# A change to a kernel

A Trainium2 kernel in raw Bass. Each change is traced through the code before it is run; then its result is given, and at the end why.

## The inputs

From the reference program:

~~~python
kernel_name = 'mk_lm_tower_d4_tok_ids512_r4_46eee4'
~~~

The reference program's inputs, by name, type and shape:

~~~text
x: int32 [2, 1024]
L0_tok_feature_table: float32 [121, 37]
L0_tok_special_embed: float32 [4, 128]
L0_tok_W1: float32 [37, 64]
L0_tok_b1: float32 [64]
L0_tok_W2: float32 [64, 128]
L0_tok_b2: float32 [128]
L0_attn_Wq: float32 [128, 128]
L0_attn_bq: float32 [128]
L0_attn_Wk: float32 [128, 128]
L0_attn_bk: float32 [128]
L0_attn_Wv: float32 [128, 128]
L0_attn_bv: float32 [128]
L0_ffn_fc1_w: float32 [512, 128]
L0_ffn_fc1_b: float32 [512]
L0_ffn_fc2_w: float32 [64, 512]
L0_ffn_fc2_b: float32 [64]
L1_attn_w_attn: float32 [128, 1544]
L1_attn_w_proj: float32 [512, 128]
L1_ffn_ln_g: float32 [128]
L1_ffn_ln_b: float32 [128]
L1_ffn_w_r: float32 [8, 128]
L1_ffn_b_r: float32 [8]
L1_ffn_W1: float32 [8, 128, 512]
L1_ffn_b1: float32 [8, 512]
L1_ffn_W2: float32 [8, 512, 128]
L1_ffn_b2: float32 [8, 128]
L2_attn_w_qkv: float32 [384, 128]
L2_attn_w_proj: float32 [128, 128]
L2_attn_b_proj: float32 [128]
L2_ffn_pos_w: float32 [128, 1, 3]
L2_ffn_pos_b: float32 [128]
L2_ffn_qkv_w: float32 [384, 128]
L2_ffn_qkv_b: float32 [384]
L2_ffn_wo_w: float32 [128, 128]
L2_ffn_wo_b: float32 [128]
L3_attn_Lambda_re: float32 [64]
L3_attn_Lambda_im: float32 [64]
L3_attn_B: float32 [64, 128, 2]
L3_attn_C: float32 [128, 64, 2]
L3_attn_D: float32 [128]
L3_attn_log_step: float32 [64]
L3_ffn_gate_w: float32 [128, 16]
L3_ffn_gate_b: float32 [16]
L3_ffn_shared_w1: float32 [128, 192]
L3_ffn_shared_b1: float32 [192]
L3_ffn_shared_w2: float32 [96, 128]
L3_ffn_shared_b2: float32 [128]
L3_ffn_shared_act: float32 [5]
L3_ffn_expert_w1: float32 [16, 128, 192]
L3_ffn_expert_b1: float32 [16, 192]
L3_ffn_expert_w2: float32 [16, 96, 128]
L3_ffn_expert_b2: float32 [16, 128]
L3_ffn_expert_act: float32 [16, 5]
~~~

## The kernel

This version passes the check below. Parts that the changes do not touch are left out, as marked.

~~~python
from contextlib import ExitStack
import numpy as np
import concourse.bass as bass
from concourse import mybir
F32 = mybir.dt.float32
I32 = mybir.dt.int32
ACT = mybir.ActivationFunctionType
ALU = mybir.AluOpType
AX = mybir.AxisListType
P = 128
D = 128
B = 2
S = 1024
# ... lines 14 to 19 left out
BANK = 512
# ... lines 21 to 76 left out
def layernorm(nc, m, name, src, dst, dstT, gain=None, shift=None, loaded=None, fetch=None, pad=None):
    with ExitStack() as ctx:
# ... lines 79 to 121 left out
        def _(pe):
            spin(pe, m, ps[:, 3, :], 8)
            for t in range(TILES):
                pe.wait_ge(normed, t + 1)
                ins = pe.transpose(ps[:, t // 4, (t % 4) * P:(t % 4 + 1) * P], dst[:, t, :], m.ident)
                if t % 4 == 3:
                    ins.then_inc(turned, 1)
                    if t < TILES - 4:
                        spin(pe, m, ps[:, 3, :], 1)
# ... lines 131 to 141 left out
def stage_l0_tables(nc, m, w):
    with ExitStack() as ctx:
# ... lines 144 to 161 left out
        ps_a, ps_e, ps_q, ps_k, ps_v, ps_s, ps_f, ps_t = (
# ... lines 163 to 218 left out
        def _(pe):
# ... lines 220 to 248 left out
            for b in range(B):
                pe.matmul(ps_s[0:VOC, b * VOC:(b + 1) * VOC], qT[:, :], kT[:, :], start=True, stop=False)
                ins = pe.matmul(ps_s[0:VOC, b * VOC:(b + 1) * VOC], m.one[0:VOC, 0:VOC], diag[:, b, :], start=False, stop=True)
# ... lines 252 to 267 left out
            pe.matmul(ps_s[:, :], m.interp, m.fc1T[:, :, :].rearrange("p c d -> p (c d)"), start=True, stop=True).then_inc(w1f_ready, 1)
# ... lines 269 to 281 left out
        def _(act):
# ... lines 283 to 313 left out
            for b in range(B):
                act.activation(prob[:, b, :], ps_s[0:VOC, b * VOC:(b + 1) * VOC], ACT.Exp, bias=nmx[:, b:b + 1],
# ... lines 316 to 321 left out
            act.activation(m.w1f[:, :], ps_s[:, :], ACT.Copy)
# ... lines 323 to 356 left out
        def _(dve):
# ... lines 358 to 410 left out
            dve.tensor_reduce(mx[:, :], ps_s[0:VOC, 0:B * VOC].rearrange("p (b v) -> p b v", b=B), AX.X, ALU.max).then_inc(max_step, 1)
# ... lines 412 to 438 left out
def stage_l0_ffn(nc, m, w):
    NP = N // 2
    with ExitStack() as ctx:
# ... lines 442 to 449 left out
        ps_s = ctx.enter_context(nc.psum_tensor("l0f_ps_s", [P, 2, BANK], F32))
        ps_h = ctx.enter_context(nc.psum_tensor("l0f_ps_h", [P, 2, BANK], F32))
        ps_c = ctx.enter_context(nc.psum_tensor("l0f_ps_c", [P, 2, BANK], F32))
        ps_o = ctx.enter_context(nc.psum_tensor("l0f_ps_o", [P, 2, BANK], F32))
# ... lines 454 to 462 left out
        turn_banks = [ps_h[:, 0, :], ps_h[:, 1, :], ps_s[:, 0, :], ps_s[:, 1, :]]
        block = ctx.enter_context(nc.Block())
        @block.tensor
        def _(pe):
# ... lines 467 to 474 left out
            for b in range(B):
                pe.matmul(ps_s[:, b, :], m.table_x[:, b, :], m.pairhot[:, b * BANK:(b + 1) * BANK], start=True,
# ... lines 477 to 485 left out
            pe.transpose(ps_s[:, 0, 0:ST], ssm.bbar[:, 0, :], m.ident[0:ST, 0:ST])
            pe.transpose(ps_s[:, 0, ST:P], ssm.bbar[:, 1, :], m.ident[0:ST, 0:ST]).then_inc(bbar_turned, 1)
# ... lines 488 to 498 left out
            for t in range(TILES):
# ... lines 500 to 503 left out
                out = ps_o[:, g % 2, (t % 4) * P:(t % 4 + 1) * P]
# ... lines 505 to 518 left out
        def _(act):
            for b in range(B):
                act.wait_ge(pairs_summed, b + 1)
                act.activation(sT[:, b * BANK:(b + 1) * BANK], ps_s[:, b, :], ACT.Copy).then_inc(pairs_copied, 1)
# ... lines 523 to 528 left out
            act.activation(ssm.w1[:, :], ps_s[:, 0, 0:P], ACT.Copy)
            act.activation(ssm.w2[:, 0:ST], ps_s[:, 0, ST:2 * ST], ACT.Copy)
            act.activation(ssm.w2[:, ST:P], ps_s[:, 0, 0:ST], ACT.Copy, scale=-1.0).then_inc(bbar_in, 1)
# ... lines 532 to 541 left out
        def _(dve):
# ... lines 543 to 608 left out
            for g in range(GROUPS):
                dve.wait_ge(out_ready, g + 1)
                dve.tensor_copy(m.h[:, 4 * g:4 * g + 4, :], ps_o[:, g % 2, :].rearrange("p (t d) -> p t d", t=4)).then_inc(out_done, 1)
# ... lines 612 to 713 left out
TH, TW = 8, 16
# ... lines 715 to 747 left out
def topk_attend(nc, m, r):
    SC = float(D) ** -0.5
    PAIR, FIRST, AHEAD = 2 * TH, 8, 4
    KEPT = 4
    nc.disable_value_cache = True
    with ExitStack() as ctx:
# ... lines 754 to 765 left out
        rden = sb("rden", [P, TH])
        accT, o, oT, out = sb("accT", [P, 2 * P]), sb("o", [P, D]), sb("oT", [P, D]), sb("out", [P, D])
        prime = sb("prime", [P, 1])
        ps_s = ctx.enter_context(nc.psum_tensor("ta_ps_s", [P, 2, S], F32))
        ps_t = ctx.enter_context(nc.psum_tensor("ta_ps_t", [P, S], F32))
        ps_o = ctx.enter_context(nc.psum_tensor("ta_ps_o", [P, BANK], F32))
        ps_p = ctx.enter_context(nc.psum_tensor("ta_ps_p", [P, BANK], F32))
        proj_ready, proj_done, q_in, v_in = sem("proj_ready"), sem("proj_done"), sem("q_in"), sem("v_in")
        late_ready, late_done, late_v_ready, late_v_done = sem("late_ready"), sem("late_done"), sem("late_v_ready"), sem("late_v_done")
        max_done = [sem("first_max"), sem("second_max")]
        s_ready, s_free, first_out, left_ready, left_exp, kept, turned, exT_in = (
            sem(x) for x in ("s_ready", "s_free", "first_out", "left_ready", "left_exp", "kept", "turned", "exT_in"))
        acc_out, acc_turned, accT_in, shifted, rden_ready = (
            sem(x) for x in ("acc_out", "acc_turned", "accT_in", "shifted", "rden_ready"))
        values_done, o_ready, o_turned, oT_in, out_ready, out_in, out_used = (
            sem(x) for x in ("values_done", "o_ready", "o_turned", "oT_in", "out_ready", "out_in", "out_used"))
        b_ready, b_in, conv_step, q_first, v_ready, v_done = (
            sem(x) for x in ("b_ready", "b_in", "conv_step", "q_first", "v_ready", "v_done"))
        block = ctx.enter_context(nc.Block())
        PAIRS = TILES // 2
        def place(eng, pair):
            at = Core()
            at.pair, at.item0, at.tile0 = pair, pair * PAIR, pair * 2
            at.key0 = [(pair + k) // (PAIRS // B) * S for k in range(2)]
            if not isinstance(pair, int):
                at.item0, at.tile0 = eng.snap(at.item0), eng.snap(at.tile0)
                if eng is nc.tensor:
                    at.key0 = [eng.snap(x) for x in at.key0]
            return at
        def steps(eng, step):
            for i in range(FIRST):
                step(place(eng, 0), i, False)
            with eng.Fori(0, PAIRS - 1) as pair:
                at = place(eng, pair)
                for i in range(FIRST, PAIR + FIRST):
                    step(at, i, False)
            for i in range(FIRST, PAIR + FIRST):
                step(place(eng, PAIRS - 1), i, True)
        def projected(seq, k):
            kind, grp, half = [(0, 0, 0), (1, 0, 0), (1, 0, 1), (0, 1, 0), (1, 1, 0), (1, 1, 1), (0, 0, 1), (0, 1, 1)][k]
            tokens = slice(seq * S + half * BANK, seq * S + (half + 1) * BANK)
            return kind, grp, tokens
        start_banks = [ps_t[:, 0:BANK], ps_t[:, BANK:2 * BANK], ps_o[:, :], ps_p[:, :]]
        @block.tensor
        def _(pe):
            def project(seq, k, bank):
                kind, grp, tokens = projected(seq, k)
                return pe.matmul(bank, r.wpad[:, kind, grp, :], r.xc[:, tokens], start=True, stop=True)
            def logits(at, i, begin=False):
                h, odd, n = i % TH, (i // TH) % 2, at.item0 + i
                grp = h // 4
                if begin:
                    pe.wait_ge(q_first, 1)
                elif h == 0:
                    pe.wait_ge(q_in, at.tile0 + (i // TH + 1))
                pe.wait_ge(s_free, n + 1)
                for half in range(2):
                    ins = pe.matmul(ps_s[:, i % 2, half * BANK:(half + 1) * BANK], qz[:, odd, h, :],
                                    kT[:, grp, bass.ds(at.key0[i // PAIR] + half * BANK, BANK)], start=True, stop=True)
                ins.then_inc(s_ready, 1)
            def step(at, i, last):
                h, n = i % TH, at.item0 + i
                if i < FIRST:
                    if i >= 1:
                        pe.wait_ge(late_done, i)
                    project(1, i, ps_p[:, :]).then_inc(late_ready, 1)
                if i >= TH and h == 2:
                    tile = at.tile0 + (i // TH - 1)
                    pe.wait_ge(acc_out, tile + 2)
                    pe.wait_ge(out_used, tile + 1)
                    for grp in range(2):
                        ins = pe.transpose(ps_p[:, grp * P:(grp + 1) * P], acc[:, grp, :], m.ident)
                    ins.then_inc(acc_turned, 1)
                if i >= TH and h == 5:
                    tile = at.tile0 + (i // TH - 1)
                    pe.wait_ge(o_ready, tile + 1)
                    pe.transpose(ps_p[:, 0:P], o[:, :], m.ident).then_inc(o_turned, 1)
                if i >= TH and h == 6:
                    tile = at.tile0 + (i // TH - 1)
                    pe.wait_ge(oT_in, tile + 1)
# ... lines 846 to 851 stand in the diff
                    for j in range(CH):
                        ins = pe.transpose(ps_t[:, j * P:(j + 1) * P], ex[:, i % 4, j * P:(j + 1) * P], m.ident)
                    ins.then_inc(turned, 1)
                if i < FIRST and i % 2 == 0:
                    if i >= 2:
                        pe.wait_ge(late_v_done, i // 2)
                    for k in range(2):
                        t, out = slice(S + (i + k) * P, S + (i + k + 1) * P), ps_o[:, (2 + k) * P:(3 + k) * P]
                        ins = pe.matmul(out, r.xc[:, t], m.wqkv3[:, 2, :], start=True, stop=True)
                    ins.then_inc(late_v_ready, 1)
                if i + AHEAD < PAIR or not last:
                    logits(at, i + AHEAD)
                if i < PAIR or not last:
                    if i % PAIR == 0:
                        pe.wait_ge(v_in, at.pair + (i // PAIR + 2))
                    if h % 4 == 3:
                        pe.wait_ge(exT_in, n + 1)
                        if h == 3:
                            pe.wait_ge(acc_out, at.tile0 + (i // TH + 1))
                        grp = h // 4
                        for j in range(CH):
                            for q in range(4):
                                ins = pe.matmul(ps_o[32 * q:32 * q + 2 * TW, grp * P:(grp + 1) * P], vseq[:, j, 4 * grp + q, :],
                                                exT[(i - 3 + q) % 8][:, j, :], start=(j == 0), stop=(j == CH - 1))
                    if h == TH - 1:
                        ins.then_inc(values_done, 1)
                if i == FIRST - 1:
                    pe.wait_ge(late_done, FIRST)
            def project_first(k):
                project(0, k, start_banks[k % 4]).then_inc(proj_ready, 1)
            for n in range(4):
                pe.matmul(ps_p[:, n:n + 1], r.brow[0:1, n // 2, n % 2, :], m.one[0:1, 0:1], start=True, stop=True)
            pe.matmul(ps_p[0:1, P:2 * P], r.bv[:, :], m.wo[:, :], start=True, stop=True).then_inc(b_ready, 1)
            spin(pe, m, ps_s[:, 0, 0:BANK], 4)
            pe.wait_ge(conv_step, 3)
            for k in range(3):
                project_first(k)
            pe.wait_ge(b_in, 2)
            project_first(3)
            pe.wait_ge(proj_done, 3)
            for i in range(2):
                logits(place(pe, 0), i, True)
            for k in range(4, 8):
                pe.wait_ge(proj_done, k - 3)
                project_first(k)
            pe.wait_ge(proj_done, 6)
            for t in range(CH):
                ins = pe.matmul(ps_t[:, t * P:(t + 1) * P], r.xc[:, t * P:(t + 1) * P], m.wqkv3[:, 2, :], start=True, stop=True)
            ins.then_inc(v_ready, 1)
            for i in range(2, AHEAD):
                logits(place(pe, 0), i, True)
            pe.wait_ge(q_in, 1)
            pe.wait_ge(v_done, 1)
            pe.wait_ge(proj_done, 8)
            pe.wait_ge(conv_step, 6)
            steps(pe, step)
        @block.scalar
        def _(act):
            def fetch_values(tile):
                act.activation(vseq[:, :, :, 0:TW + 1], r.v[:, bass.ds(tile, CH), :, :], ACT.Copy).then_inc(v_in, 1)
            def copy_projection(seq, k, bank):
                kind, grp, tokens = projected(seq, k)
                return act.activation((qT, kT)[kind][:, grp, tokens], bank, ACT.Identity, bias=r.bpad[:, kind, grp:grp + 1])
            def all_exp(at, i):
                act.wait_ge(shifted, at.item0 + (i + 1))
                act.wait_ge(first_out, at.item0 + (i + 1))
                act.nop(nofuse=True)
                act.activation(ex[:, i % 4, :], ps_s[:, i % 2, :], ACT.Exp, bias=ntop[:, i % 4:i % 4 + 1], scale=SC).then_inc(s_free, 1)
            def shift(at, i):
                act.wait_ge(max_done[0], at.item0 + (i + 1))
                act.activation(ntop[:, i % 4:i % 4 + 1], top[:, i % 2, 0, 0:1], ACT.Copy, scale=-SC).then_inc(shifted, 1)
            def turn(at, i):
                act.wait_ge(turned, at.item0 + (i + 1))
                act.activation(exT[i % 8].rearrange("p j q -> p (j q)"), ps_t[:, :], ACT.Copy).then_inc(exT_in, 1)
            def step(at, i, last):
                h, n = i % TH, at.item0 + i
                if i + 1 < PAIR or not last:
                    all_exp(at, i + 1)
                if i < PAIR or not last:
                    act.wait_ge(left_ready, n + 1)
                    act.activation(left[:, i % 4, :], left[:, i % 4, :], ACT.Exp, bias=ntop[:, i % 4:i % 4 + 1], scale=SC).then_inc(left_exp, 1)
                if i >= TH and h == 1:
                    act.wait_ge(values_done, at.tile0 + i // TH)
                    act.activation(acc[:, :, :].rearrange("p g q -> p (g q)"), ps_o[:, 0:2 * P], ACT.Copy).then_inc(acc_out, 1)
                if i >= TH and h == 2:
                    act.wait_ge(acc_turned, at.tile0 + i // TH)
                    act.activation(accT[:, :], ps_p[:, 0:2 * P], ACT.Copy).then_inc(accT_in, 1)
                if i >= TH and h == 5:
                    act.wait_ge(o_turned, at.tile0 + i // TH)
                    act.activation(oT[:, :], ps_p[:, 0:P], ACT.Copy).then_inc(oT_in, 1)
                if i >= TH and h == 6:
                    act.wait_ge(out_ready, at.tile0 + i // TH)
                    act.activation(out[:, :], ps_p[:, 0:P], ACT.Copy).then_inc(out_in, 1)
                if 1 <= i <= PAIR or (i > PAIR and not last):
                    turn(at, i - 1)
                if i + 2 < PAIR or not last:
                    shift(at, i + 2)
                if i < FIRST:
                    act.wait_ge(late_ready, i + 1)
                    copy_projection(1, i, ps_p[:, :]).then_inc(late_done, 1)
                if i < FIRST and i % 2 == 1:
                    act.wait_ge(late_v_ready, i // 2 + 1)
                    act.activation(r.v[:, CH + i - 1:CH + i + 1, :, 0:TW],
                                   ps_o[:, 2 * P:4 * P].rearrange("p (t h d) -> p t h d", t=2, h=TH), ACT.Copy).then_inc(late_v_done, 1)
                if i == FIRST - 1:
                    act.wait_ge(late_v_done, FIRST // 2)
                if i == PAIR and not last:
                    act.wait_ge(values_done, at.tile0 + 2)
# ... lines 960 to 962 left out
            act.sem_inc(s_free, 2)
# ... lines 964 to 983 left out
        def _(pool):
# ... lines 985 to 990 left out
            def step(at, i, last):
                if i < PAIR or not last:
# ... lines 993 to 995 left out
                if i >= TH and h == 3:
                    tile = at.tile0 + (i // TH - 1)
# ... lines 998 to 1001 left out
                if i >= TH and h == 7:
                    tile = at.tile0 + (i // TH - 1)
                    pool.wait_ge(out_in, tile + 1)
# ... lines 1005 to 1008 left out
                if i == FIRST - 1:
                    pool.wait_ge(late_done, FIRST)
# ... lines 1011 to 1020 left out
        def _(dve):
            def first_max(at, i):
                dve.wait_ge(s_ready, at.item0 + (i + 1))
                dve.nop(nofuse=True)
                dve.max(top[:, i % 2, 0, :], ps_s[:, i % 2, :]).then_inc(max_done[0], 1)
            def first_replace(at, i):
# ... lines 1027 to 1029 left out
                dve.match_replace(left[:, i % 4, :], top[:, i % 2, 0, :], ps_s[:, i % 2, :], -BIG).then_inc(first_out, 1)
# ... lines 1031 to 1038 left out
            def step(at, i, last):
                more, here = i + 1 < PAIR or not last, i < PAIR or not last
# ... lines 1041 to 1048 left out
                if i >= TH and i % TH == 3:
                    tile = at.tile0 + (i // TH - 1)
                    dve.wait_ge(accT_in, tile + 1)
                    dve.reciprocal(rden[:, :], accT[:, :].rearrange("p (h d) -> p h d", h=TH)[:, :, TW]).then_inc(rden_ready, 1)
            for b in range(B):
# ... lines 1054 to 1061 left out
                if b == 0:
                    dve.wait_ge(b_ready, 1)
                    dve.tensor_copy(r.bpad[:, :, :].rearrange("p a b -> p (a b)"), ps_p[:, 0:4]).then_inc(b_in, 1)
                    dve.tensor_tensor(r.wo_b[:, :], r.wo_b[:, :], ps_p[0:1, P:2 * P], ALU.add).then_inc(b_in, 1)
# ... lines 1066 to 1079 left out
def ssm_run(nc, m, r):
    JOBS = N // BANK
    with ExitStack() as ctx:
# ... lines 1083 to 1089 left out
        ps_o = ctx.enter_context(nc.psum_tensor("l3r_ps_o", [P, 2, BANK], F32))
# ... lines 1091 to 1094 left out
        def _(pe):
# ... lines 1096 to 1101 left out
            for j in range(JOBS):
# ... lines 1103 to 1108 left out
                for t in range(4):
                    c = slice(t * P, (t + 1) * P)
                    pe.matmul(ps_o[:, j % 2, c], u[:, j % 2, c], r.v1[:, :], start=True, stop=False)
                    pe.matmul(ps_o[:, j % 2, c], v[:, j % 2, c], r.v2[:, :], start=False, stop=False)
                    ins = pe.matmul(ps_o[:, j % 2, c], m.xnT[:, j * BANK + t * P:j * BANK + (t + 1) * P], r.dd[:, :], start=False, stop=True)
                ins.then_inc(out_ready, 1)
        @block.vector
        def _(dve):
            def add(j):
                dve.wait_ge(out_ready, j + 1)
                hh = m.h[:, 4 * j:4 * j + 4, :]
                dve.tensor_tensor(hh, hh, ps_o[:, j % 2, :].rearrange("p (t d) -> p t d", t=4), ALU.add).then_inc(out_used, 1)
# ... lines 1121 to 1214 left out
def l3_experts(nc, m, r, w):
# ... lines 1216 to 1220 left out
    with ExitStack() as ctx:
# ... lines 1222 to 1330 left out
        def _(pe):
# ... lines 1332 to 1391 left out
            for t in range(TILES):
                ins = pe.transpose(banks[t // 4][:, (t % 4) * P:(t % 4 + 1) * P], r.gates[:, t, :], m.ident)
                if t % 4 == 3:
                    ins.then_inc(gates_turned, 1)
                    spin(pe, m, ps_h[:, 3, :], 1)
# ... lines 1397 to 1510 left out
def slots(nc, m, r, name, E, blocks, scale=None, warm=0):
    with ExitStack() as ctx:
# ... lines 1513 to 1522 left out
        ps_t = ctx.enter_context(nc.psum_tensor(f"{name}_ps_t", [P, BANK], F32))
# ... lines 1524 to 1528 left out
        def _(pe):
# ... lines 1530 to 1532 left out
            spin(pe, m, ps_w, warm)
# ... lines 1534 to 1615 left out
def l1_norm(nc, m, r):
    with ExitStack() as ctx:
# ... lines 1618 to 1666 left out
        def _(pe):
            spin(pe, m, ps[:, 3, :], 8)
            for t in range(TILES):
                pe.wait_ge(normed, t + 1)
                ins = pe.transpose(ps[:, t // 4, (t % 4) * P:(t % 4 + 1) * P], r.hn[:, t, :], m.ident)
                if t % 4 == 3:
                    ins.then_inc(turned, 1)
                    if t < TILES - 4:
                        spin(pe, m, ps[:, 3, :], 1)
# ... lines 1676 to 1681 left out
def l1_experts_l2_attn(nc, m, r, w):
# ... lines 1683 to 1687 left out
    with ExitStack() as ctx:
# ... lines 1689 to 1691 left out
        at = [8 * 512 + N]
# ... lines 1693 to 1709 left out
        at[0] = 0
# ... lines 1711 to 1835 left out
        def _(pe):
# ... lines 1837 to 1917 left out
            spin(pe, m, ps[:, 4, :], 20)
# ... lines 1919 to 1933 left out
            spin(pe, m, ps[:, 7, :], 24)
            sums(0)
            spin(pe, m, ps[:, 7, :], 10)
# ... lines 1937 to 1943 left out
            spin(pe, m, ps[:, 7, :], 6)
            sums(3)
            outputs(1)
            spin(pe, m, ps[:, 7, :], 4)
# ... lines 1948 to 2154 left out
def spin(pe, m, bank, n):
    for _ in range(n):
        pe.matmul(bank[:, 0:256], m.ident, m.consts[:, 0:256], start=True, stop=True)
# ... lines 2158 to 2609 left out
    at, part = 0, {}
# ... lines 2611 to 2615 left out
    m.quarter, m.order, m.before, m.firsts = part["quarter"], part["order"], part["before"], part["firsts"]
# ... lines 2617 to 2685 left out
~~~

## The check

Each version is built for the chip and then run in the instruction-level simulator with its race detector on. The run must end, and the outputs must be finite and agree with the reference within bounds. A version can fail by a data race, a semaphore race, a deadlock, NaN or inf, wrong values, a read of memory that it has not written, or a refusal by the build. The simulator fills memory that was never written with NaN and refuses most reads of bytes that still belong to an earlier tile.

## Change 1, to the kernel above

~~~diff
--- before.py
+++ after.py
@@ -846,6 +846,9 @@
                     pe.matmul(ps_p[:, 0:P], oT[:, :], m.wo[:, :], start=True, stop=False)
                     pe.matmul(ps_p[:, 0:P], m.one[0:1, :], r.wo_b[:, :], start=False, stop=True).then_inc(out_ready, 1)
                 if i < PAIR or not last:
+                    if i % 4 != 3 and i + AHEAD < PAIR + FIRST:
+                        pe.wait_ge(s_free, n + 1)
+                        spin(pe, m, ps_s[:, i % 2, 0:BANK], 2)
                     if i >= 1:
                         pe.wait_ge(exT_in, at.item0 + i)
                     pe.wait_ge(kept, n + (KEPT + 1))
~~~

### Trace

1. The diff has one hunk, in the tensor queue's `step` of `topk_attend`. Before the transposes of `ex`, when `i % 4 != 3` and `i + AHEAD < PAIR + FIRST` (i < 20), it adds `pe.wait_ge(s_free, n + 1)` and `spin(pe, m, ps_s[:, i % 2, 0:BANK], 2)`. It touches semaphore `s_free` (waited on, not raised) and columns 0 to 255 of the first bank of one half of `ps_s`. No new tensor, tag or shape appears.

2. Operand legality. `spin` runs `pe.matmul(bank[:, 0:256], m.ident, m.consts[:, 0:256], start=True, stop=True)`. The output is 256 fp32 columns in one 2 KiB bank. `ps_s` is `[P, 2, S]` F32, four banks, so half 0 starts on a bank edge and half 1 two banks later. The setup already calls `spin(pe, m, ps_s[:, 0, 0:BANK], 4)` with the same operands, written before any logits are there. The operands are legal; what remains is what the target holds.

3. Can the new wait block? `act.sem_inc(s_free, 2)` supplies 2, and each `all_exp` adds 1. `logits` for item n waits for `s_free` at n + 1, meaning that exps up to item n - 2 are complete. At step i the queue has already issued `logits` through item n + 3: the setup issues 0 to 3, and step i issues i + 4 only after the transposes. The logits of n + 3 needed `s_free >= n + 4`. The added wait for n + 1 is therefore always met already. It adds no deadlock, and it orders nothing new either.

4. What does `ps_s[:, i % 2, :]` hold at the new spin? Step 0: `logits(place(pe, 0), 0, True)` wrote half 0. Item 2, from `for i in range(2, AHEAD)`, waited for `s_free >= 3` (the exp of item 0) and overwrote half 0. Item 3 did likewise in half 1. So at step 0 half 0 holds item 2's scores, not a finished item's.

5. Who still reads item 2? `first_max` waits on `s_ready` at 3, then runs `dve.max(top[:, i % 2, 0, :], ps_s[:, i % 2, :])`. `first_replace` reads the same half, and `all_exp` reads it with `act.activation(ex[:, i % 4, :], ps_s[:, i % 2, :], ACT.Exp, ...)`. All three readers use the full S columns, including 0 to 255.

6. Does something between the logits of item 2 and the spin make the tensor queue wait for these reads? The printed waits are `s_free >= 4` for item 3 (the exp of item 1), `q_in` 1, `v_done` 1, `proj_done` 8 and `conv_step` 6. In step 0 there is no `late_done` wait, and `i >= TH` is false. None of these is raised by item 2's max, replace or exp. The exp of item 2 would bring `s_free` to 5, whereas the spin asks for 1. `exT_in` and `kept` are waited on after the spin and cannot protect it.

7. Is the other direction ordered, with the spin before the readers? `s_ready` reaches 3 on the second matmul of item 2's logits, issued before the spin, and the spin raises nothing. `max` may start while the spin is writing. The Trainium skill's PSUM page says that a tensor write and a vector or scalar access to one bank and quadrant at the same time is a collision, which the hardware does not arbitrate.

8. A middle trip: with `at.item0` = 16 and i = 10, n = 26. Half 0 then holds item 28, issued in step 8 after `s_free >= 29`. The spin asks for 27. The release of item 28's scores is `s_free >= 31`, which comes only at `logits` of item 30, later in step 10. The offset is two items in every trip.

9. Last trip: `last` is true and the outer `if` admits only i < 16. At i = 14, n = 126, the half was last assigned at step 12, where `i + AHEAD < PAIR` is false, so it holds item 126, whose exp needs `s_free` 129. The added wait asks for 127. That wait does not guard item 126's exp either, though earlier steps have already failed.

10. Values: `start=True` replaces the first 256 scores with a product of constants. If this happens before `max` or exp reads, the attention is wrong. This is a consequence of the same overwrite; the access pair itself is unordered on every schedule and is met at item 2 first.

11. Forecast: the new wait protects the item two places behind the one the half holds. The race detector should report the tensor write in `ps_s` against the vector read by `max` or `match_replace`, or against the scalar exp. Wrong values rank behind it, and no deadlock follows from the new lines.

Verdict before the run: it fails with a data race (chance of passing: 3 in 100).

### Result

The version failed with a data race.

~~~text
PsumBankConflict: PSUM bank conflict (core 0): PE WRITE(ta_ps_s) and the earlier DVE READ(ta_ps_s) both use PSUM bank 0, partitions 0-31, and nothing orders them: the earlier instruction is DVE instruction #883 and engine PE is only synchronized with DVE instructions through #879.
Prior Instruction I-11852 : DVE MatchReplace out=[dt.float32@ta_left_set+2048:[[4096, 128], [1, 1024]]] in=[dt.float32@ta_top_set:[[32, 128], [1, 8]], dt.float32@ta_ps_s_set:[[2048, 128], [1, 1024]]] imm_value=-1e+30  update:S[ta_first_out]++1
Current Instruction I-9321 :  PE Matmult wait:S[ta_s_free]>=1 out=[dt.float32@ta_ps_s_set:[[2048, 128], [1, 256]]] in=[dt.float32@consts_set:[[2998, 128], [1, 256]], dt.float32@consts_set:[[2998, 128], [1, 128]]] start_tensor_calc=True stop_tensor_calc=True tile_size=(128, 128) tile_position=(0, 0) 
~~~

## Trying a fix

Steps 4 to 6 found it: the PE Matmult with `s_free` >= 1 is step 0's spin; DVE MatchReplace #883 (`left` offset 2048, slot 2) reads item 2; PE knows DVE only through #879. The spin needs a dead bank: `ps_t`, once `exT_in` confirms the previous item's copy.

~~~diff
--- before.py
+++ after.py
@@ -847,9 +847,8 @@
                     pe.matmul(ps_p[:, 0:P], m.one[0:1, :], r.wo_b[:, :], start=False, stop=True).then_inc(out_ready, 1)
                 if i < PAIR or not last:
-                    if i % 4 != 3 and i + AHEAD < PAIR + FIRST:
-                        pe.wait_ge(s_free, n + 1)
-                        spin(pe, m, ps_s[:, i % 2, 0:BANK], 2)
                     if i >= 1:
                         pe.wait_ge(exT_in, at.item0 + i)
+                    if i % 4 != 3 and i + AHEAD < PAIR + FIRST:
+                        spin(pe, m, ps_t[:, 0:BANK], 2)
                     pe.wait_ge(kept, n + (KEPT + 1))
                     for j in range(CH):
~~~

After `exT_in` reaches `at.item0 + i`, the scalar copy of the previous item has left `ps_t`, and this item's transposes overwrite the spun columns before `turned` rises. At i = 0 the setup waits on `v_done` and `proj_done` cover the bank. The dropped `s_free` wait was always met, so no count changes. The remaining risk is a left-out reader of `ps_t` that only `kept` orders, which is unlikely because the pool cannot read PSUM. Chance of passing: 93 in 100.

The patched version passed the check.

The run confirms that spinning in `ps_t` after the `exT_in` wait passes, and the patch cures the fault. The version was not run on a chip. It gives up the spins' overlap with the wait for the previous item's copy; they can still fill the `kept` wait. That `v_done` and `proj_done` free `ps_t` at i = 0 rests on left-out lines. By the same argument `ps_t[:, BANK:2 * BANK]` would serve at the same point, but it was not run.

## Why change 1 failed

The rule comes from the code: a `ps_s` half is free only after its current item's exp, and item k's exp brings `s_free` to k + 3. In the passing kernel, after the setup spin, `logits` alone writes a half and waits for that half's previous item. A chip would be harmed: scores can be overwritten, and the Trainium skill's PSUM page calls a simultaneous tensor write and vector read of one bank and quadrant a collision.

The trace in hindsight. Steps 3 to 6 decided it for the step that the message reports: the wait for 1 was already met, half 0 held item 2, and nothing waited for its readers. The reader reported, `match_replace`, is one of the candidates in step 11.

Step 9 is false in "the half was last assigned at step 12": item 126 is issued at i = 10, since 10 + 4 = 14 < 16, and step 12 issues no logits in the last trip. Its conclusion, item 126 with exp at 129 against a wait for 127, stands.

Step 11 is false in "two places behind the one the half holds": a wait for n + 1 releases item n - 2 and the half holds item n + 2, so the gap is four. Step 3's "through item n + 3" and step 8's "in every trip" also fail at the end of the last trip: at i = 13 and 14 the queue has issued only through item 127, and at i = 14 the half holds item n itself. The added wait is still already met there.

Step 6's list of printed waits leaves out `q_first` 1, which item 3's `logits` also waits for; item 0's `logits` had already waited for it, so it orders no reader of item 2 and the conclusion stands. The wrong values of step 10 were not observed, because the first run stopped at the conflict; the patched version drops the `ps_s` overwrite that would cause them.

To carry over. When a write is added into a buffer of a pipeline that issues ahead, work out which item the buffer holds at that point and check that a wait before the write covers that item's last reader; the current step's item may be a different one.
